# A change to a kernel

A Trainium2 kernel in raw Bass. Each change is traced through the code before it is run; then its result is given, and at the end why.

## The inputs

From the reference program:

~~~python
kernel_name = 'mk_gnn_preln_d2_gnn_r32_7ff68d'
~~~

The reference program's inputs, by name, type and shape:

~~~text
x: float32 [256, 512]
src: int32 [4352]
dst: int32 [4352]
L0_gnn_W: float32 [512, 512]
L0_gnn_b: float32 [512]
L0_gnn_diffusion_weights: float32 [4]
L1_gnn_W1: float32 [512, 2048]
L1_gnn_b1: float32 [2048]
L1_gnn_W2: float32 [2048, 512]
L1_gnn_b2: float32 [512]
~~~

## The kernel

This version passes the check below. Parts that the changes do not touch are left out, as marked.

~~~python
from contextlib import ExitStack
import concourse.bass as bass
from concourse import mybir
F32 = mybir.dt.float32
F32R = mybir.dt.float32r
BF16 = mybir.dt.bfloat16
I32 = mybir.dt.int32
ALU = mybir.AluOpType
ACT = mybir.ActivationFunctionType
AX = mybir.AxisListType
P = 128
EPS = 1e-5
NORM_FLOOR = 1e-12
GROUP = 64
TINY = 1e-30
def gnn_block(nc, x, src, dst, w, b, dw, w1, b1, w2, b2, out):
    N, D = x.shape
    E = src.shape[0]
    H = w1.shape[1]
    NT = N // P
    DT = D // P
    HT = H // P
    ET = E // P
    NG = D // GROUP
    UNIT = DT * D
    UPM = H // D
    PER = D // P
    PAIRS = ET // 2
    assert ET % 2 == 0
    ONEHOTS = 4
    GROUPS = [2] * ((PAIRS - 3) // 2) + [1] * (PAIRS - (PAIRS - 3) // 2 * 2)
    HALF = D // 2
    ZR = 3
    UNITS = 1 + 2 * UPM
    RAW = 3
    SLOTS = UNITS - 2
    slot = [u if u < SLOTS else u - SLOTS for u in range(UNITS)]
    with ExitStack() as ctx:
        def sb(name, shape, dt=F32):
            return ctx.enter_context(nc.sbuf_tensor(name, shape, dt))
        def sem(name):
            return ctx.enter_context(nc.semaphore(name))
        raw = sb("raw", [P, RAW, DT, D])
        wt_hi = sb("wt_hi", [P, SLOTS, DT, D], F32R)
        wt_lo = sb("wt_lo", [P, SLOTS, DT, D], F32R)
        x_sb = sb("x_sb", [P, NT, D])
        work = sb("work", [P, NT, D])
        temp = sb("temp", [P, NT, D])
        feat_hi = sb("feat_hi", [P, DT, N], F32R)
        feat_lo = sb("feat_lo", [P, DT, N], F32R)
        node_hi = sb("node_hi", [P, NT, D], F32R)
        node_lo = sb("node_lo", [P, NT, D], F32R)
        z_sb = sb("z_sb", [P, ZR, N])
        z_hi = sb("z_hi", [P, ZR, N], F32R)
        z_lo = sb("z_lo", [P, ZR, N], F32R)
        onehots = sb("onehots", [P, ONEHOTS, 2, N, 2], BF16)
        count_t = sb("count_t", [P, NT, N])
        both = temp[:, 1, :].rearrange("p (t n) -> p t n", n=N)
        m_t = sb("m_t", [P, NT, N], F32R)
        s_adj = sb("s_adj", [P, NT, N], F32R)
        poly_hi = sb("poly_hi", [P, NT, N], F32R)
        poly_lo = sb("poly_lo", [P, NT, N], F32R)
        b_hi = sb("b_hi", [P, NT, N], F32R)
        b_lo = sb("b_lo", [P, NT, N], F32R)
        column = sb("column", [P, N, 2], BF16)
        row = sb("row", [P, NT])
        eye = sb("eye", [P, NT, N])
        ones_r = sb("ones_r", [P, P], F32R)
        wi_hi = sb("wi_hi", [P, 3, P], F32R)
        wi_lo = sb("wi_lo", [P, 3, P], F32R)
# ... lines 71 to 84 left out
        dw_sb = sb("dw_sb", [P, 4])
# ... lines 86 to 88 left out
        minus_half = sb("minus_half", [P, NT])
        rstd = sb("rstd", [P, NT])
        shift = sb("shift", [P, NT])
        stats2 = sb("stats2", [P, NT, 6])
        mean_var2 = sb("mean_var2", [P, NT, 2])
        root2, inv2, inv2_dinv, newton_a, newton_b, scale2, shift2 = (
            sb(n, [P, NT]) for n in ("root2", "inv2", "inv2_dinv", "newton_a", "newton_b", "scale2",
                                     "shift2"))
        row_sum = sb("row_sum", [P, NT])
        r_inv = sb("r_inv", [P, NT])
        r_w3 = sb("r_w3", [P, NT])
        deg = sb("deg", [P, NT])
        dinv = sb("dinv", [P, NT])
        dinv_eye = work[:, 1, 0:N].rearrange("p (t n) -> p t n", n=P)
        dinv_row = sb("dinv_row", [P, N])
        norm = sb("norm", [P, 6, NT, NG])
        tiny = sb("tiny", [P, 1])
        eps = sb("eps", [P, 1])
        floor_scale = sb("floor_scale", [P, NT])
        deg_root = sb("deg_root", [P, NT])
        ps = [ctx.enter_context(nc.psum_tensor(f"bank{i}", [P, 512], F32)) for i in range(8)]
        ps_count = [ps[0], ps[1]]
        ps_h0t = [ps[2], ps[3]]
        ps_bias1 = ps[6][:, 0:HT]
        ps_q = [ps[4], ps[5]]
        ps_tr = [ps[6], ps[7]]
        ps_kp = [ps[2], ps[3]]
        ps_b = [ps[0], ps[1]]
        ps_deg = [ps[2][:, 384:386], ps[3][:, 384:386]]
        ps_dinv = ps[2][:, 0:N]
        ps_bq = [ps[6], ps[7]]
        ps_agg = [ps[0], ps[1], ps[2], ps[3]]
        ps_z = [ps[6], ps[7], ps[0]]
        ps_v = [ps[2], ps[3]]
        ps_out = [ps[4], ps[5]]
        ps_deg_root = ps[5][0:1, 0:N]
        ident = eye[:, 0, 0:P]
        w_eye = temp[:, 1, 0:3 * P].rearrange("p (k n) -> p k n", n=P)
        edges_in, dw_in, bias0_in, bias1_in, bias2_in = (
            sem(n) for n in ("edges_in", "dw_in", "bias0_in", "bias1_in", "bias2_in"))
        x_in = [sem(f"x_in{t}") for t in range(NT)]
        unit_in = [sem(f"unit_in{u}") for u in range(UNITS)]
        stored = sem("stored")
        w_eye_done = sem("w_eye_done")
        iota_done, consts_done, rstd_done, dinv_done, m_t_done, bias0_lo_done, bias2_lo_done = (
            sem(n) for n in ("iota_done", "consts_done", "rstd_done", "dinv_done", "m_t_done", "bias0_lo_done",
                             "bias2_lo_done"))
        deg_root_done, floor_scale_done = (
            sem(n) for n in ("deg_root_done", "floor_scale_done"))
        hi_done = [sem(f"hi_done{u}") for u in range(UNITS)]
        lo_done = [sem(f"lo_done{u}") for u in range(UNITS)]
        table_ready = sem("table_ready")
        count_t_done = [sem(f"count_t_done{t}") for t in range(NT)]
        poly_hi_done = [sem(f"poly_hi_done{t}") for t in range(NT)]
        h0_done, bias0_hi_done, bias1_done, h0t_hi_done, wi_hi_done = (
            sem(n) for n in ("h0_done", "bias0_hi_done", "bias1_done", "h0t_hi_done", "wi_hi_done"))
        b_hi_done, q_hi_done, relu_done, dinv_row_done, deg_root_hi_done, bias2_hi_done = (
            sem(n) for n in ("b_hi_done", "q_hi_done", "relu_done", "dinv_row_done", "deg_root_hi_done",
                             "bias2_hi_done"))
        root2_done, h1_hi_done, agg_hi_done, z_done, v_hi_done, square_done, root3_done = (
            sem(n) for n in ("root2_done", "h1_hi_done", "agg_hi_done", "z_done", "v_hi_done", "square_done",
                             "root3_done"))
        eye_done, var_done, shift_done, onehot_done, h0t_lo_done, s_done, r_done = (
            sem(n) for n in ("eye_done", "var_done", "shift_done", "onehot_done", "h0t_lo_done", "s_done", "r_done"))
        wi_lo_done, poly_lo_done, b_lo_done, q_lo_done, deg_done, dinv_eye_done = (
            sem(n) for n in ("wi_lo_done", "poly_lo_done", "b_lo_done", "q_lo_done", "deg_done", "dinv_eye_done"))
        x1_done, var2_done, shift2_done, h1_lo_done, agg_done, diag_r_done = (
            sem(n) for n in ("x1_done", "var2_done", "shift2_done", "h1_lo_done", "agg_done", "diag_r_done"))
        z_hi_done, z_lo_done, v_lo_done, sum_done, scaled_done, deg_root_lo_done, dve_own = (
            sem(n) for n in ("z_hi_done", "z_lo_done", "v_lo_done", "sum_done", "scaled_done",
                             "deg_root_lo_done", "dve_own"))
        tile_done = [sem(f"tile_done{t}") for t in range(NT)]
        agg_lo_done = [sem(f"agg_lo_done{c}") for c in range(DT)]
        counted, h0t_ps_done, bias1_ps_done, tr_ps_done, kp_ps_done, b_ps_done, q_ps_done = (
            sem(n) for n in ("counted", "h0t_ps_done", "bias1_ps_done", "tr_ps_done", "kp_ps_done", "b_ps_done",
                             "q_ps_done"))
        deg_ps_done, dinv_ps_done, deg_root_ps_done, bq_ps_done, agg_ps_done, z_ps_done, z_used, v_ps_done, out_ps_done = (
            sem(n) for n in ("deg_ps_done", "dinv_ps_done", "deg_root_ps_done", "bq_ps_done", "agg_ps_done", "z_ps_done", "z_used",
                             "v_ps_done", "out_ps_done"))
# ... lines 168 to 172 left out
        def unit_dram(u):
            return w_rows if u == 0 else w1_rows[u - 1] if u <= UPM else w2_rows[u - 1 - UPM]
        def w_part(part, c):
            return part[:, slot[0], c, :]
        def w1_part(part, c, j):
            return part[:, slot[1 + j // PER], c, (j % PER) * P:(j % PER + 1) * P]
        def w2_part(part, j):
            return part[:, slot[1 + UPM + j // PER], j % PER, :]
        def work_feat(c):
            return work[:].rearrange("p t d -> p (t d)")[:, c * N:(c + 1) * N]
        def agg_lo(eng, unit, c):
            eng.wait_ge(agg_hi_done, c + 1)
            unit.tensor_tensor(feat_lo[:, c, :], work_feat(c), feat_hi[:, c, :].bitcast(F32),
                               ALU.subtract).then_inc(agg_lo_done[c], 1)
        def split_waits(eng, u, part_done):
            if u == UNITS - 2:
                eng.wait_ge(q_ps_done, NT)
            if u == UNITS - 1:
                eng.wait_ge(z_ps_done, PER)
# ... lines 192 to 207 left out
        def _(pool):
            nc.gpsimd.iota(column[:], [[1, N], [0, 2]], base=0, channel_multiplier=0,
                           allow_small_or_imprecise_dtypes=True).then_inc(iota_done, 1)
            nc.gpsimd.iota(row[:], [[P, NT]], base=0, channel_multiplier=1,
                           allow_small_or_imprecise_dtypes=True).then_inc(iota_done, 1)
            nc.gpsimd.memset(minus_half[:], -0.5).then_inc(consts_done, 1)
            nc.gpsimd.memset(ones_r[:].bitcast(F32), 1.0).then_inc(consts_done, 1)
            nc.gpsimd.memset(tiny[:], TINY).then_inc(consts_done, 1)
            nc.gpsimd.memset(eps[:], EPS).then_inc(consts_done, 1)
            pool.wait_ge(dw_in, 16)
            pool.wait_ge(eye_done, NT)
            for k in range(3):
                nc.gpsimd.tensor_scalar(w_eye[:, k, :], ident, dw_sb[:, k:k + 1], 0.0, ALU.mult,
# ... lines 221 to 224 left out
            def split_lo(u, c):
                pool.wait_ge(hi_done[u], c + 1)
                split_waits(pool, u, lo_done)
                nc.gpsimd.tensor_tensor(wt_lo[:, slot[u], c, :], raw[:, u % RAW, c, :],
                                        wt_hi[:, slot[u], c, :].bitcast(F32), ALU.subtract).then_inc(lo_done[u], 1)
# ... lines 230 to 235 left out
            nc.gpsimd.tensor_tensor(bias0_lo, bias0, bias0_hi.bitcast(F32),
                                    ALU.subtract).then_inc(bias0_lo_done, 1)
            for c in range(DT):
                split_lo(1, c)
            pool.wait_ge(eye_done, NT)
            for t in range(NT):
                pool.wait_ge(count_t_done[t], 1)
                nc.gpsimd.tensor_tensor(m_t[:, t, :], count_t[:, t, :], eye[:, t, :], ALU.add).then_inc(m_t_done, 1)
            pool.wait_ge(deg_done, NT)
            nc.gpsimd.tensor_tensor(dinv[:], deg[:], minus_half[:], ALU.pow).then_inc(dinv_done, 1)
            pool.wait_ge(dinv_done, 1)
            nc.gpsimd.tensor_tensor(deg_root[:], deg[:], dinv[:], ALU.mult).then_inc(deg_root_done, 1)
            nc.gpsimd.tensor_scalar(floor_scale[:], dinv[:], 1.0 / NORM_FLOOR, 0.0, ALU.mult,
                                    ALU.add).then_inc(floor_scale_done, 1)
            for c in range(2):
                split_lo(3, c)
            pool.wait_ge(bias2_hi_done, 1)
            nc.gpsimd.tensor_tensor(bias2_lo, bias2[:], bias2_hi.bitcast(F32), ALU.subtract).then_inc(bias2_lo_done, 1)
            for c in range(2, DT):
                split_lo(3, c)
            for c in range(2):
                split_lo(4, c)
# ... lines 258 to 269 left out
        def _(act):
# ... lines 271 to 275 left out
            def split_hi(u, c):
                if c == 0:
                    act.wait_ge(unit_in[u], 16)
                    split_waits(act, u, hi_done)
                nc.scalar.activation(wt_hi[:, slot[u], c, :], raw[:, u % RAW, c, :], ACT.Copy).then_inc(hi_done[u], 1)
            act.wait_ge(consts_done, 2)
            nc.scalar.activation(ready[:], ones_r[:, 0:1].bitcast(F32), ACT.Sqrt).then_inc(table_ready, 1)
            act.wait_ge(w_eye_done, 3)
            nc.scalar.activation(wi_hi[:], w_eye, ACT.Copy).then_inc(wi_hi_done, 1)
            for c in range(2):
                split_hi(0, c)
# ... lines 287 to 302 left out
            act.wait_ge(bias1_ps_done, 1)
            nc.scalar.activation(bias1[:], ps_bias1, ACT.Copy).then_inc(bias1_done, 1)
            act.wait_ge(counted, PAIRS)
            nc.scalar.activation(count_t[:, 0, :], ps_count[0][:, 0:N], ACT.Copy).then_inc(count_t_done[0], 1)
            def q_hi(t):
                act.wait_ge(q_ps_done, t + 1)
                nc.scalar.activation(node_hi[:, t, :], ps_q[t][:], ACT.Copy).then_inc(q_hi_done, 1)
            act.wait_ge(r_done, 1)
            nc.scalar.activation(poly_hi[:, 0, :], s_adj[:, 0, :].bitcast(F32), ACT.Copy,
                                 scale=r_w3[:, 0:1]).then_inc(poly_hi_done[0], 1)
            q_hi(0)
            split_hi(2, 2)
            for t in range(NT):
# ... lines 316 to 332 left out
            split_hi(3, 2)
            act.wait_ge(deg_root_ps_done, 1)
            nc.scalar.activation(deg_root_hi, ps_deg_root, ACT.Copy).then_inc(deg_root_hi_done, 1)
            act.wait_ge(consts_done, 4)
            act.wait_ge(var2_done, 1)
            nc.scalar.activation(root2[:], mean_var2[:, :, 1], ACT.Sqrt, bias=eps[:]).then_inc(root2_done, 1)
            split_hi(3, 3)
            for t in range(NT):
                act.wait_ge(shift2_done, 1)
                for k in range(2):
                    at = slice(k * HALF, (k + 1) * HALF)
# ... lines 344 to 379 left out
        def _(dve):
            own = [0]
            def mine(ins):
                own[0] += 1
                ins.then_inc(dve_own, 1)
                return own[0]
            def after(ins):
                dve.wait_ge(dve_own, mine(ins))
            def split_lo(u, c):
                dve.wait_ge(hi_done[u], c + 1)
                nc.vector.tensor_tensor(wt_lo[:, slot[u], c, :], raw[:, u % RAW, c, :],
                                        wt_hi[:, slot[u], c, :].bitcast(F32), ALU.subtract).then_inc(lo_done[u], 1)
            dve.wait_ge(iota_done, 2)
            for t in range(NT):
                nc.vector.tensor_scalar(eye[:, t, :], column[:, :, 0], row[:, t:t + 1], None, ALU.is_equal).then_inc(eye_done, 1)
            dve.wait_ge(edges_in, 32)
            after(nc.vector.tensor_copy(edge_b[:].rearrange("p q s e -> p s q e"),
                                        edge_i[:].rearrange("p s (q e) -> p s q e", e=2)))
            def onehot(g):
                q, n = sum(GROUPS[:g]), GROUPS[g]
                if q + n > ONEHOTS:
                    dve.wait_ge(counted, q + n - ONEHOTS)
                full = [P, 2 * n, N, 2]
                nc.vector.tensor_tensor(
                    onehots[:, q % ONEHOTS:q % ONEHOTS + n].rearrange("p q s v e -> p (q s) v e"),
                    edge_b[:, q:q + n].rearrange("p q s e -> p (q s) e").unsqueeze(2).broadcast_to(full),
                    column[:].unsqueeze(1).broadcast_to(full), ALU.is_equal).then_inc(onehot_done, n)
# ... lines 407 to 422 left out
            for k in range(2):
                dve.wait_ge(h0t_hi_done, k + 1)
                nc.vector.tensor_tensor(feat_lo[:, 2 * k:2 * k + 2, :], ps_h0t[k][:].rearrange("p (c n) -> p c n", n=N),
                                        feat_hi[:, 2 * k:2 * k + 2, :].bitcast(F32), ALU.subtract).then_inc(h0t_lo_done, 1)
            dve.wait_ge(counted, PAIRS)
            nc.vector.tensor_copy(count_t[:, 1, :], ps_count[1][:, 0:N]).then_inc(count_t_done[1], 1)
            for t in range(NT):
                dve.wait_ge(tr_ps_done, t + 1)
                dve.wait_ge(count_t_done[t], 1)
                n_both = mine(nc.vector.tensor_tensor(both[:, t, :], ps_tr[t][:, 0:N], count_t[:, t, :], ALU.add))
            for t in range(NT):
                dve.wait_ge(dve_own, n_both - NT + 1 + t)
                nc.vector.scalar_tensor_tensor(out=s_adj[:, t, :], in0=both[:, t, :], scalar=1.0,
                                               in1=eye[:, t, :], op0=ALU.min, op1=ALU.add,
                                               accum_out=row_sum[:, t:t + 1]).then_inc(s_done, 1)
            dve.wait_ge(s_done, NT)
            after(nc.vector.reciprocal(r_inv[:], row_sum[:]))
            nc.vector.tensor_scalar(r_w3[:], r_inv[:], dw_sb[:, 3:4], None, ALU.mult).then_inc(r_done, 1)
            dve.wait_ge(r_done, 1)
            nc.vector.tensor_scalar(poly_hi[:, 1, :], s_adj[:, 1, :].bitcast(F32), r_w3[:, 1:2], None,
                                    ALU.mult).then_inc(poly_hi_done[1], 1)
            for t in range(NT):
                dve.wait_ge(poly_hi_done[t], 1)
                nc.vector.scalar_tensor_tensor(out=poly_lo[:, t, :], in0=s_adj[:, t, :].bitcast(F32),
                                               scalar=r_w3[:, t:t + 1], in1=poly_hi[:, t, :].bitcast(F32),
                                               op0=ALU.mult, op1=ALU.subtract).then_inc(poly_lo_done, 1)
            for t in range(NT):
                nc.vector.tensor_scalar(diag_r[:, t, :], ident, row_sum[:, t:t + 1], None, ALU.mult).then_inc(diag_r_done, 1)
            def q_lo(t):
                dve.wait_ge(q_hi_done, t + 1)
                nc.vector.tensor_tensor(node_lo[:, t, :], ps_q[t][:], node_hi[:, t, :].bitcast(F32),
                                        ALU.subtract).then_inc(q_lo_done, 1)
            q_lo(0)
            for t in range(NT):
                dve.wait_ge(poly_hi_done[t], 2)
                nc.vector.scalar_tensor_tensor(out=poly_lo[:, t, :], in0=ps_kp[t][:, 0:N], scalar=r_inv[:, t:t + 1],
                                               in1=poly_hi[:, t, :].bitcast(F32), op0=ALU.mult,
# ... lines 460 to 474 left out
            def x1(t):
                dve.wait_ge(relu_done, t + 1)
                nc.vector.tensor_tensor(x_sb[:, t, :], temp[:, t, :], x_sb[:, t, :], ALU.add).then_inc(x1_done, 1)
            def x1_stats(t):
                dve.wait_ge(x1_done, t + 1)
                return mine(nc.vector.bn_stats(stats2[:, t, :], x_sb[:, t, :]))
            def x1_norm(t):
                dve.wait_ge(shift2_done, 1)
                return mine(nc.vector.tensor_scalar(temp[:, t, :], x_sb[:, t, :], scale2[:, t:t + 1],
                                                    shift2[:, t:t + 1], ALU.mult, ALU.add))
            def h1_lo(t, n_norm):
                dve.wait_ge(dve_own, n_norm)
                for k in range(2):
                    at = slice(k * HALF, (k + 1) * HALF)
                    dve.wait_ge(h1_hi_done, 2 * t + k + 1)
                    nc.vector.scalar_tensor_tensor(out=node_lo[:, t, at], in0=temp[:, t, at], scalar=0.0,
                                                   in1=node_hi[:, t, at].bitcast(F32), op0=ALU.max,
                                                   op1=ALU.subtract).then_inc(h1_lo_done, 1)
            for t in range(NT):
                x1(t)
                n_stats = x1_stats(t)
            for t in range(NT):
                dve.wait_ge(dve_own, n_stats - NT + 1 + t)
                last = nc.vector.bn_aggr(mean_var2[:, t, :], stats2[:, t, :])
                if t < NT - 1:
                    n_moments = mine(last)
            last.then_inc(var2_done, 1)
            dve.wait_ge(deg_root_hi_done, 1)
            nc.vector.tensor_tensor(deg_root_lo, ps_deg_root, deg_root_hi.bitcast(F32),
                                    ALU.subtract).then_inc(deg_root_lo_done, 1)
            mean2, var2 = mean_var2[:, :, 0], mean_var2[:, :, 1]
            dve.wait_ge(root2_done, 1)
            after(nc.vector.reciprocal(inv2[:], root2[:]))
            dve.wait_ge(dve_own, n_moments)
            dve.wait_ge(var2_done, 1)
            n_a = mine(nc.vector.scalar_tensor_tensor(out=newton_a[:], in0=var2, scalar=EPS, in1=inv2[:],
                                                      op0=ALU.add, op1=ALU.mult))
            n_d = mine(nc.vector.tensor_tensor(inv2_dinv[:], inv2[:], dinv[:], ALU.mult))
            dve.wait_ge(dve_own, n_a)
            n_b = mine(nc.vector.scalar_tensor_tensor(out=newton_b[:], in0=newton_a[:], scalar=-0.5, in1=inv2[:],
                                                      op0=ALU.mult, op1=ALU.mult))
            dve.wait_ge(dve_own, max(n_b, n_d))
            after(nc.vector.scalar_tensor_tensor(out=scale2[:], in0=newton_b[:], scalar=1.5, in1=inv2_dinv[:],
                                                 op0=ALU.add, op1=ALU.mult))
            nc.vector.scalar_tensor_tensor(out=shift2[:], in0=mean2, scalar=-1.0, in1=scale2[:],
                                           op0=ALU.mult, op1=ALU.mult).then_inc(shift2_done, 1)
            n_norm0 = x1_norm(0)
            n_norm1 = x1_norm(1)
# ... lines 523 to 565 left out
        def _(pe):
            def product(bank, terms, done=None, start=True, stop=True):
                for i, (stationary, moving) in enumerate(terms):
                    last = nc.tensor.matmul(bank, stationary, moving, start=start and i == 0,
                                            stop=stop and i == len(terms) - 1)
                if done is not None:
                    last.then_inc(done, 1)
            def q_terms(t):
                at = slice(t * P, (t + 1) * P)
                return ([(feat_hi[:, c, at], w_part(wt_hi, c)) for c in range(DT)]
                        + [(feat_hi[:, c, at], w_part(wt_lo, c)) for c in range(DT)]
                        + [(ones_r[0:1, :], bias0_hi), (ones_r[0:1, :], bias0_lo)]
                        + [(feat_lo[:, c, at], w_part(wt_hi, c)) for c in range(DT)])
            terms = [q_terms(t) for t in range(NT)]
            LAST = len(terms[0])
            def q_part(t, first, end):
                product(ps_q[t][:], terms[t][first:end], q_ps_done if end == LAST else None, start=first == 0,
                        stop=end == LAST)
            for q in range(PAIRS):
                pe.wait_ge(onehot_done, q + 1)
                for e in range(2):
                    for s in range(NT):
# ... lines 588 to 608 left out
            q_part(0, 4, 8)
            pe.wait_ge(bias1_done, 1)
            for t in range(NT):
                for s in range(NT):
                    pe.wait_ge(count_t_done[s], 1)
                    last = nc.tensor.transpose(ps_tr[t][:, s * P:(s + 1) * P], count_t[:, s, t * P:(t + 1) * P], ident)
                last.then_inc(tr_ps_done, 1)
            pe.wait_ge(consts_done, 2)
            pe.wait_ge(bias0_lo_done, 1)
            pe.wait_ge(h0t_lo_done, 2)
            q_part(0, 8, LAST)
            def times_wi(banks, k, start):
                for m in range(NT):
                    for part in (wi_hi, wi_lo):
                        nc.tensor.matmul(banks[m][:, 0:N], part[:, k, :], s_adj[:, m, :], start=start and part is wi_hi,
                                         stop=False, skip_group_check=True)
            def times_poly(banks, poly_count, done):
                for c in range(NT):
                    pe.wait_ge(poly_lo_done, poly_count + c + 1)
                    for m in range(NT):
                        at = slice(m * P, (m + 1) * P)
                        for part in (poly_hi, poly_lo):
                            last = nc.tensor.matmul(banks[m][:, 0:N], s_adj[:, c, at], part[:, c, :], start=False,
                                                    stop=c == NT - 1 and part is poly_lo, skip_group_check=True)
                        if c == NT - 1:
                            last.then_inc(done, 1)
# ... lines 635 to 644 left out
                    nc.tensor.matmul(ps_b[m][:, m * P:(m + 1) * P], part[:, 0, :], diag_r[:, m, :], start=False,
                                     stop=False, skip_group_check=True)
            q_part(1, 8, 10)
            times_poly(ps_b, NT, b_ps_done)
            q_part(1, 10, LAST)
            pe.wait_ge(m_t_done, NT)
            for t in range(NT):
                product(ps_deg[t], [(m_t[:, s, t * P:(t + 1) * P], ones_r[:, 0:2]) for s in range(NT)], deg_ps_done)
            pe.wait_ge(b_lo_done, NT)
            pe.wait_ge(q_lo_done, NT)
            for t in range(NT):
                at = slice(t * P, (t + 1) * P)
                product(ps_bq[t][:], [(l[:, s, at], r[:, s, :]) for s in range(NT)
                                      for l, r in ((b_hi, node_hi), (b_lo, node_hi), (b_hi, node_lo))], bq_ps_done)
            pe.wait_ge(dinv_eye_done, NT)
            for t in range(NT):
                last = nc.tensor.matmul(ps_dinv[:, t * P:(t + 1) * P], ones_r[:].bitcast(F32), dinv_eye[:, t, :],
# ... lines 662 to 664 left out
            for t in range(NT):
                last = nc.tensor.matmul(ps_deg_root[:, t * P:(t + 1) * P], deg_root[:, t:t + 1], ident, start=True,
                                        stop=True)
            last.then_inc(deg_root_ps_done, 1)
            pe.wait_ge(deg_root_lo_done, 1)
            pe.wait_ge(bias2_lo_done, 1)
            for t in range(NT):
                at = slice(t * P, (t + 1) * P)
# ... lines 673 to 678 left out
                    product(ps_agg[c][:, 0:N], [(part[:, s, c * P:(c + 1) * P], m_t[:, s, :])
                                                for part in (node_hi, node_lo)],
                            agg_ps_done if s == NT - 1 else None, start=s == 0, stop=s == NT - 1)
            def hidden(j):
                pe.wait_ge(lo_done[1 + j // PER], DT)
                if j >= ZR:
                    pe.wait_ge(z_done, j - ZR + 1)
                for c in range(DT):
                    if j == 0:
                        pe.wait_ge(agg_lo_done[c], 1)
                    product(ps_z[j % ZR][:, 0:N], [(w1_part(l, c, j), r[:, c, :]) for l, r in
                                                   ((wt_hi, feat_hi), (wt_hi, feat_lo), (wt_lo, feat_hi))],
                            z_ps_done if c == DT - 1 else None, start=c == 0, stop=c == DT - 1)
            def project(j, t, done=None):
                pe.wait_ge(z_lo_done, j + 1)
                pe.wait_ge(lo_done[1 + UPM + j // PER], j % PER + 1)
                at = slice(t * P, (t + 1) * P)
                product(ps_v[t][:], [(l[:, j % ZR, at], w2_part(r, j))
                                     for l, r in ((z_hi, wt_hi), (z_lo, wt_hi), (z_hi, wt_lo))],
                        done, start=j == 0, stop=j == HT - 1)
            LAG = 2
            for j in range(HT):
                hidden(j)
                if j >= LAG:
                    project(j - LAG, 0)
                    project(j - LAG, 1, z_used)
            for t in range(NT):
                for j in range(HT - LAG, HT):
                    project(j, t, v_ps_done if j == HT - 1 else None)
# ... lines 708 to 714 left out
_INS = ['x', 'src', 'dst', 'L0_gnn_W', 'L0_gnn_b', 'L0_gnn_diffusion_weights', 'L1_gnn_W1', 'L1_gnn_b1', 'L1_gnn_W2',
        'L1_gnn_b2']
def kernel(**inputs):
# ... lines 718 to 723 left out
    for name in _INS:
        a = _np.ascontiguousarray(inputs[name])
        arrays[f"in_{name}"] = a
        args.append(nc.dram_tensor(f"in_{name}", a.shape, _mybir.dt.from_np(a.dtype), kind="ExternalInput").ap())
    out = nc.dram_tensor("out", inputs['x'].shape, _mybir.dt.float32, kind="ExternalOutput").ap()
# ... lines 729 to 732 left out
~~~

## The check

Each version is built for the chip and then run in the instruction-level simulator with its race detector on. The run must end, and the outputs must be finite and agree with the reference within bounds. A version can fail by a data race, a semaphore race, a deadlock, NaN or inf, wrong values, a read of memory that it has not written, or a refusal by the build. The simulator fills memory that was never written with NaN and refuses most reads of bytes that still belong to an earlier tile.

## Change 1, to the kernel above

~~~diff
--- before.py
+++ after.py
@@ -31,6 +31,8 @@
     GROUPS = [2] * ((PAIRS - 3) // 2) + [1] * (PAIRS - (PAIRS - 3) // 2 * 2)
     HALF = D // 2
     ZR = 3
+    WARM_START = 38
+    WARM_NORM = 24
     UNITS = 1 + 2 * UPM
     RAW = 3
     SLOTS = UNITS - 2
@@ -54,8 +56,7 @@
         z_hi = sb("z_hi", [P, ZR, N], F32R)
         z_lo = sb("z_lo", [P, ZR, N], F32R)
         onehots = sb("onehots", [P, ONEHOTS, 2, N, 2], BF16)
-        count_t = sb("count_t", [P, NT, N])
-        both = temp[:, 1, :].rearrange("p (t n) -> p t n", n=N)
+        count_r = sb("count_r", [P, NT, N], F32R)
         m_t = sb("m_t", [P, NT, N], F32R)
         s_adj = sb("s_adj", [P, NT, N], F32R)
         poly_hi = sb("poly_hi", [P, NT, N], F32R)
@@ -64,7 +65,8 @@
         b_lo = sb("b_lo", [P, NT, N], F32R)
         column = sb("column", [P, N, 2], BF16)
         row = sb("row", [P, NT])
-        eye = sb("eye", [P, NT, N])
+        eye_r = sb("eye_r", [P, NT, N], F32R)
+        eye = eye_r[:].bitcast(F32)
         ones_r = sb("ones_r", [P, P], F32R)
         wi_hi = sb("wi_hi", [P, 3, P], F32R)
         wi_lo = sb("wi_lo", [P, 3, P], F32R)
@@ -91,19 +93,18 @@
         shift = sb("shift", [P, NT])
         stats2 = sb("stats2", [P, NT, 6])
         mean_var2 = sb("mean_var2", [P, NT, 2])
-        root2, inv2, inv2_dinv, newton_a, newton_b, scale2, shift2 = (
-            sb(n, [P, NT]) for n in ("root2", "inv2", "inv2_dinv", "newton_a", "newton_b", "scale2",
-                                     "shift2"))
+        var_eps2, rstd2, scale2, shift2 = (
+            sb(n, [P, NT]) for n in ("var_eps2", "rstd2", "scale2", "shift2"))
         row_sum = sb("row_sum", [P, NT])
         r_inv = sb("r_inv", [P, NT])
-        r_w3 = sb("r_w3", [P, NT])
+        r_w3, r_w3_lo = (sb(n, [P, NT]) for n in ("r_w3", "r_w3_lo"))
+        r_w3_hi = sb("r_w3_hi", [P, NT], F32R)
         deg = sb("deg", [P, NT])
         dinv = sb("dinv", [P, NT])
         dinv_eye = work[:, 1, 0:N].rearrange("p (t n) -> p t n", n=P)
         dinv_row = sb("dinv_row", [P, N])
         norm = sb("norm", [P, 6, NT, NG])
         tiny = sb("tiny", [P, 1])
-        eps = sb("eps", [P, 1])
         floor_scale = sb("floor_scale", [P, NT])
         deg_root = sb("deg_root", [P, NT])
         ps = [ctx.enter_context(nc.psum_tensor(f"bank{i}", [P, 512], F32)) for i in range(8)]
@@ -113,16 +114,17 @@
         ps_q = [ps[4], ps[5]]
         ps_tr = [ps[6], ps[7]]
         ps_kp = [ps[2], ps[3]]
-        ps_b = [ps[0], ps[1]]
+        ps_b = [ps[6], ps[7]]
         ps_deg = [ps[2][:, 384:386], ps[3][:, 384:386]]
         ps_dinv = ps[2][:, 0:N]
-        ps_bq = [ps[6], ps[7]]
+        ps_bq = [ps[0], ps[1]]
         ps_agg = [ps[0], ps[1], ps[2], ps[3]]
         ps_z = [ps[6], ps[7], ps[0]]
         ps_v = [ps[2], ps[3]]
         ps_out = [ps[4], ps[5]]
         ps_deg_root = ps[5][0:1, 0:N]
         ident = eye[:, 0, 0:P]
+        ident_r = eye_r[:, 0, 0:P]
         w_eye = temp[:, 1, 0:3 * P].rearrange("p (k n) -> p k n", n=P)
         edges_in, dw_in, bias0_in, bias1_in, bias2_in = (
             sem(n) for n in ("edges_in", "dw_in", "bias0_in", "bias1_in", "bias2_in"))
@@ -130,24 +132,25 @@
         unit_in = [sem(f"unit_in{u}") for u in range(UNITS)]
         stored = sem("stored")
         w_eye_done = sem("w_eye_done")
-        iota_done, consts_done, rstd_done, dinv_done, m_t_done, bias0_lo_done, bias2_lo_done = (
-            sem(n) for n in ("iota_done", "consts_done", "rstd_done", "dinv_done", "m_t_done", "bias0_lo_done",
+        iota_done, consts_done, rstd_done, dinv_done, rstd2_done, bias0_lo_done, bias2_lo_done = (
+            sem(n) for n in ("iota_done", "consts_done", "rstd_done", "dinv_done", "rstd2_done", "bias0_lo_done",
                              "bias2_lo_done"))
         deg_root_done, floor_scale_done = (
             sem(n) for n in ("deg_root_done", "floor_scale_done"))
         hi_done = [sem(f"hi_done{u}") for u in range(UNITS)]
         lo_done = [sem(f"lo_done{u}") for u in range(UNITS)]
         table_ready = sem("table_ready")
-        count_t_done = [sem(f"count_t_done{t}") for t in range(NT)]
+        count_done = [sem(f"count_done{t}") for t in range(NT)]
         poly_hi_done = [sem(f"poly_hi_done{t}") for t in range(NT)]
         h0_done, bias0_hi_done, bias1_done, h0t_hi_done, wi_hi_done = (
             sem(n) for n in ("h0_done", "bias0_hi_done", "bias1_done", "h0t_hi_done", "wi_hi_done"))
         b_hi_done, q_hi_done, relu_done, dinv_row_done, deg_root_hi_done, bias2_hi_done = (
             sem(n) for n in ("b_hi_done", "q_hi_done", "relu_done", "dinv_row_done", "deg_root_hi_done",
                              "bias2_hi_done"))
-        root2_done, h1_hi_done, agg_hi_done, z_done, v_hi_done, square_done, root3_done = (
-            sem(n) for n in ("root2_done", "h1_hi_done", "agg_hi_done", "z_done", "v_hi_done", "square_done",
+        h1_hi_done, agg_hi_done, z_done, v_hi_done, square_done, root3_done = (
+            sem(n) for n in ("h1_hi_done", "agg_hi_done", "z_done", "v_hi_done", "square_done",
                              "root3_done"))
+        ones_done, m_t_done, r_hi_done = (sem(n) for n in ("ones_done", "m_t_done", "r_hi_done"))
         eye_done, var_done, shift_done, onehot_done, h0t_lo_done, s_done, r_done = (
             sem(n) for n in ("eye_done", "var_done", "shift_done", "onehot_done", "h0t_lo_done", "s_done", "r_done"))
         wi_lo_done, poly_lo_done, b_lo_done, q_lo_done, deg_done, dinv_eye_done = (
@@ -211,9 +214,7 @@
             nc.gpsimd.iota(row[:], [[P, NT]], base=0, channel_multiplier=1,
                            allow_small_or_imprecise_dtypes=True).then_inc(iota_done, 1)
             nc.gpsimd.memset(minus_half[:], -0.5).then_inc(consts_done, 1)
-            nc.gpsimd.memset(ones_r[:].bitcast(F32), 1.0).then_inc(consts_done, 1)
             nc.gpsimd.memset(tiny[:], TINY).then_inc(consts_done, 1)
-            nc.gpsimd.memset(eps[:], EPS).then_inc(consts_done, 1)
             pool.wait_ge(dw_in, 16)
             pool.wait_ge(eye_done, NT)
             for k in range(3):
@@ -237,10 +238,6 @@
                                     ALU.subtract).then_inc(bias0_lo_done, 1)
             for c in range(DT):
                 split_lo(1, c)
-            pool.wait_ge(eye_done, NT)
-            for t in range(NT):
-                pool.wait_ge(count_t_done[t], 1)
-                nc.gpsimd.tensor_tensor(m_t[:, t, :], count_t[:, t, :], eye[:, t, :], ALU.add).then_inc(m_t_done, 1)
             pool.wait_ge(deg_done, NT)
             nc.gpsimd.tensor_tensor(dinv[:], deg[:], minus_half[:], ALU.pow).then_inc(dinv_done, 1)
             pool.wait_ge(dinv_done, 1)
@@ -251,6 +248,8 @@
                 split_lo(3, c)
             pool.wait_ge(bias2_hi_done, 1)
             nc.gpsimd.tensor_tensor(bias2_lo, bias2[:], bias2_hi.bitcast(F32), ALU.subtract).then_inc(bias2_lo_done, 1)
+            pool.wait_ge(var2_done, 1)
+            nc.gpsimd.tensor_tensor(rstd2[:], var_eps2[:], minus_half[:], ALU.pow).then_inc(rstd2_done, 1)
             for c in range(2, DT):
                 split_lo(3, c)
             for c in range(2):
@@ -278,7 +277,7 @@
                     act.wait_ge(unit_in[u], 16)
                     split_waits(act, u, hi_done)
                 nc.scalar.activation(wt_hi[:, slot[u], c, :], raw[:, u % RAW, c, :], ACT.Copy).then_inc(hi_done[u], 1)
-            act.wait_ge(consts_done, 2)
+            act.wait_ge(ones_done, 1)
             nc.scalar.activation(ready[:], ones_r[:, 0:1].bitcast(F32), ACT.Sqrt).then_inc(table_ready, 1)
             act.wait_ge(w_eye_done, 3)
             nc.scalar.activation(wi_hi[:], w_eye, ACT.Copy).then_inc(wi_hi_done, 1)
@@ -303,13 +302,13 @@
             act.wait_ge(bias1_ps_done, 1)
             nc.scalar.activation(bias1[:], ps_bias1, ACT.Copy).then_inc(bias1_done, 1)
             act.wait_ge(counted, PAIRS)
-            nc.scalar.activation(count_t[:, 0, :], ps_count[0][:, 0:N], ACT.Copy).then_inc(count_t_done[0], 1)
+            nc.scalar.activation(count_r[:, 0, :], ps_count[0][:, 0:N], ACT.Copy).then_inc(count_done[0], 1)
             def q_hi(t):
                 act.wait_ge(q_ps_done, t + 1)
                 nc.scalar.activation(node_hi[:, t, :], ps_q[t][:], ACT.Copy).then_inc(q_hi_done, 1)
-            act.wait_ge(r_done, 1)
+            act.wait_ge(r_hi_done, 1)
             nc.scalar.activation(poly_hi[:, 0, :], s_adj[:, 0, :].bitcast(F32), ACT.Copy,
-                                 scale=r_w3[:, 0:1]).then_inc(poly_hi_done[0], 1)
+                                 scale=r_w3_hi[:, 0:1].bitcast(F32)).then_inc(poly_hi_done[0], 1)
             q_hi(0)
             split_hi(2, 2)
             for t in range(NT):
@@ -333,9 +332,6 @@
             split_hi(3, 2)
             act.wait_ge(deg_root_ps_done, 1)
             nc.scalar.activation(deg_root_hi, ps_deg_root, ACT.Copy).then_inc(deg_root_hi_done, 1)
-            act.wait_ge(consts_done, 4)
-            act.wait_ge(var2_done, 1)
-            nc.scalar.activation(root2[:], mean_var2[:, :, 1], ACT.Sqrt, bias=eps[:]).then_inc(root2_done, 1)
             split_hi(3, 3)
             for t in range(NT):
                 act.wait_ge(shift2_done, 1)
@@ -389,9 +385,10 @@
                 dve.wait_ge(hi_done[u], c + 1)
                 nc.vector.tensor_tensor(wt_lo[:, slot[u], c, :], raw[:, u % RAW, c, :],
                                         wt_hi[:, slot[u], c, :].bitcast(F32), ALU.subtract).then_inc(lo_done[u], 1)
+            nc.vector.memset(ones_r[:].bitcast(F32), 1.0).then_inc(ones_done, 1)
             dve.wait_ge(iota_done, 2)
             for t in range(NT):
-                nc.vector.tensor_scalar(eye[:, t, :], column[:, :, 0], row[:, t:t + 1], None, ALU.is_equal).then_inc(eye_done, 1)
+                nc.vector.tensor_scalar(eye_r[:, t, :], column[:, :, 0], row[:, t:t + 1], None, ALU.is_equal).then_inc(eye_done, 1)
             dve.wait_ge(edges_in, 32)
             after(nc.vector.tensor_copy(edge_b[:].rearrange("p q s e -> p s q e"),
                                         edge_i[:].rearrange("p s (q e) -> p s q e", e=2)))
@@ -425,27 +422,24 @@
                 nc.vector.tensor_tensor(feat_lo[:, 2 * k:2 * k + 2, :], ps_h0t[k][:].rearrange("p (c n) -> p c n", n=N),
                                         feat_hi[:, 2 * k:2 * k + 2, :].bitcast(F32), ALU.subtract).then_inc(h0t_lo_done, 1)
             dve.wait_ge(counted, PAIRS)
-            nc.vector.tensor_copy(count_t[:, 1, :], ps_count[1][:, 0:N]).then_inc(count_t_done[1], 1)
+            nc.vector.tensor_copy(count_r[:, 1, :], ps_count[1][:, 0:N]).then_inc(count_done[1], 1)
             for t in range(NT):
                 dve.wait_ge(tr_ps_done, t + 1)
-                dve.wait_ge(count_t_done[t], 1)
-                n_both = mine(nc.vector.tensor_tensor(both[:, t, :], ps_tr[t][:, 0:N], count_t[:, t, :], ALU.add))
-            for t in range(NT):
-                dve.wait_ge(dve_own, n_both - NT + 1 + t)
-                nc.vector.scalar_tensor_tensor(out=s_adj[:, t, :], in0=both[:, t, :], scalar=1.0,
+                nc.vector.scalar_tensor_tensor(out=s_adj[:, t, :], in0=ps_tr[t][:, 0:N], scalar=1.0,
                                                in1=eye[:, t, :], op0=ALU.min, op1=ALU.add,
                                                accum_out=row_sum[:, t:t + 1]).then_inc(s_done, 1)
             dve.wait_ge(s_done, NT)
             after(nc.vector.reciprocal(r_inv[:], row_sum[:]))
-            nc.vector.tensor_scalar(r_w3[:], r_inv[:], dw_sb[:, 3:4], None, ALU.mult).then_inc(r_done, 1)
-            dve.wait_ge(r_done, 1)
-            nc.vector.tensor_scalar(poly_hi[:, 1, :], s_adj[:, 1, :].bitcast(F32), r_w3[:, 1:2], None,
+            nc.vector.tensor_scalar(r_w3_hi[:], r_inv[:], dw_sb[:, 3:4], None, ALU.mult).then_inc(r_hi_done, 1)
+            n_w3 = mine(nc.vector.tensor_scalar(r_w3[:], r_inv[:], dw_sb[:, 3:4], None, ALU.mult))
+            dve.wait_ge(r_hi_done, 1)
+            nc.vector.tensor_scalar(poly_hi[:, 1, :], s_adj[:, 1, :].bitcast(F32), r_w3_hi[:, 1:2].bitcast(F32), None,
                                     ALU.mult).then_inc(poly_hi_done[1], 1)
-            for t in range(NT):
-                dve.wait_ge(poly_hi_done[t], 1)
-                nc.vector.scalar_tensor_tensor(out=poly_lo[:, t, :], in0=s_adj[:, t, :].bitcast(F32),
-                                               scalar=r_w3[:, t:t + 1], in1=poly_hi[:, t, :].bitcast(F32),
-                                               op0=ALU.mult, op1=ALU.subtract).then_inc(poly_lo_done, 1)
+            dve.wait_ge(dve_own, n_w3)
+            after(nc.vector.tensor_tensor(r_w3_lo[:], r_w3[:], r_w3_hi[:].bitcast(F32), ALU.subtract))
+            for t in range(NT):
+                nc.vector.tensor_scalar(poly_lo[:, t, :], s_adj[:, t, :].bitcast(F32), r_w3_lo[:, t:t + 1], None,
+                                        ALU.mult).then_inc(poly_lo_done, 1)
             for t in range(NT):
                 nc.vector.tensor_scalar(diag_r[:, t, :], ident, row_sum[:, t:t + 1], None, ALU.mult).then_inc(diag_r_done, 1)
             def q_lo(t):
@@ -453,6 +447,9 @@
                 nc.vector.tensor_tensor(node_lo[:, t, :], ps_q[t][:], node_hi[:, t, :].bitcast(F32),
                                         ALU.subtract).then_inc(q_lo_done, 1)
             q_lo(0)
+            for t in range(NT):
+                dve.wait_ge(count_done[t], 1)
+                nc.vector.tensor_tensor(m_t[:, t, :], ps_count[t][:, 0:N], eye[:, t, :], ALU.add).then_inc(m_t_done, 1)
             for t in range(NT):
                 dve.wait_ge(poly_hi_done[t], 2)
                 nc.vector.scalar_tensor_tensor(out=poly_lo[:, t, :], in0=ps_kp[t][:, 0:N], scalar=r_inv[:, t:t + 1],
@@ -479,9 +476,8 @@
                 dve.wait_ge(x1_done, t + 1)
                 return mine(nc.vector.bn_stats(stats2[:, t, :], x_sb[:, t, :]))
             def x1_norm(t):
-                dve.wait_ge(shift2_done, 1)
-                return mine(nc.vector.tensor_scalar(temp[:, t, :], x_sb[:, t, :], scale2[:, t:t + 1],
-                                                    shift2[:, t:t + 1], ALU.mult, ALU.add))
+                return mine(nc.vector.tensor_scalar(temp[:, t, :], x_sb[:, t, :], mean_var2[:, t, 0:1],
+                                                    scale2[:, t:t + 1], ALU.subtract, ALU.mult))
             def h1_lo(t, n_norm):
                 dve.wait_ge(dve_own, n_norm)
                 for k in range(2):
@@ -495,28 +491,16 @@
                 n_stats = x1_stats(t)
             for t in range(NT):
                 dve.wait_ge(dve_own, n_stats - NT + 1 + t)
-                last = nc.vector.bn_aggr(mean_var2[:, t, :], stats2[:, t, :])
-                if t < NT - 1:
-                    n_moments = mine(last)
-            last.then_inc(var2_done, 1)
+                n_moments = mine(nc.vector.bn_aggr(mean_var2[:, t, :], stats2[:, t, :]))
+            dve.wait_ge(dve_own, n_moments)
+            nc.vector.tensor_scalar(var_eps2[:], mean_var2[:, :, 1], EPS, None, ALU.add).then_inc(var2_done, 1)
             dve.wait_ge(deg_root_hi_done, 1)
             nc.vector.tensor_tensor(deg_root_lo, ps_deg_root, deg_root_hi.bitcast(F32),
                                     ALU.subtract).then_inc(deg_root_lo_done, 1)
-            mean2, var2 = mean_var2[:, :, 0], mean_var2[:, :, 1]
-            dve.wait_ge(root2_done, 1)
-            after(nc.vector.reciprocal(inv2[:], root2[:]))
-            dve.wait_ge(dve_own, n_moments)
-            dve.wait_ge(var2_done, 1)
-            n_a = mine(nc.vector.scalar_tensor_tensor(out=newton_a[:], in0=var2, scalar=EPS, in1=inv2[:],
-                                                      op0=ALU.add, op1=ALU.mult))
-            n_d = mine(nc.vector.tensor_tensor(inv2_dinv[:], inv2[:], dinv[:], ALU.mult))
-            dve.wait_ge(dve_own, n_a)
-            n_b = mine(nc.vector.scalar_tensor_tensor(out=newton_b[:], in0=newton_a[:], scalar=-0.5, in1=inv2[:],
-                                                      op0=ALU.mult, op1=ALU.mult))
-            dve.wait_ge(dve_own, max(n_b, n_d))
-            after(nc.vector.scalar_tensor_tensor(out=scale2[:], in0=newton_b[:], scalar=1.5, in1=inv2_dinv[:],
-                                                 op0=ALU.add, op1=ALU.mult))
-            nc.vector.scalar_tensor_tensor(out=shift2[:], in0=mean2, scalar=-1.0, in1=scale2[:],
+            dve.wait_ge(rstd2_done, 1)
+            n_scale = mine(nc.vector.tensor_tensor(scale2[:], rstd2[:], dinv[:], ALU.mult))
+            dve.wait_ge(dve_own, n_scale)
+            nc.vector.scalar_tensor_tensor(out=shift2[:], in0=mean_var2[:, :, 0], scalar=-1.0, in1=scale2[:],
                                            op0=ALU.mult, op1=ALU.mult).then_inc(shift2_done, 1)
             n_norm0 = x1_norm(0)
             n_norm1 = x1_norm(1)
@@ -581,6 +565,11 @@
             def q_part(t, first, end):
                 product(ps_q[t][:], terms[t][first:end], q_ps_done if end == LAST else None, start=first == 0,
                         stop=end == LAST)
+            def keep_warm(bank, count):
+                for _ in range(count):
+                    nc.tensor.matmul(bank[:, 0:P], ones_r[:], ones_r[:], start=True, stop=True)
+            pe.wait_ge(ones_done, 1)
+            keep_warm(ps_q[0], WARM_START)
             for q in range(PAIRS):
                 pe.wait_ge(onehot_done, q + 1)
                 for e in range(2):
@@ -609,11 +598,14 @@
             q_part(0, 4, 8)
             pe.wait_ge(bias1_done, 1)
             for t in range(NT):
+                pe.wait_ge(count_done[t], 1)
+                nc.tensor.matmul(ps_tr[t][:, 0:N], ident_r, count_r[:, t, :], start=True, stop=False,
+                                 skip_group_check=True)
                 for s in range(NT):
-                    pe.wait_ge(count_t_done[s], 1)
-                    last = nc.tensor.transpose(ps_tr[t][:, s * P:(s + 1) * P], count_t[:, s, t * P:(t + 1) * P], ident)
+                    pe.wait_ge(count_done[s], 1)
+                    last = nc.tensor.matmul(ps_tr[t][:, s * P:(s + 1) * P], count_r[:, s, t * P:(t + 1) * P], ident_r,
+                                            start=False, stop=s == NT - 1, skip_group_check=True)
                 last.then_inc(tr_ps_done, 1)
-            pe.wait_ge(consts_done, 2)
             pe.wait_ge(bias0_lo_done, 1)
             pe.wait_ge(h0t_lo_done, 2)
             q_part(0, 8, LAST)
@@ -622,9 +614,10 @@
                     for part in (wi_hi, wi_lo):
                         nc.tensor.matmul(banks[m][:, 0:N], part[:, k, :], s_adj[:, m, :], start=start and part is wi_hi,
                                          stop=False, skip_group_check=True)
-            def times_poly(banks, poly_count, done):
+            def times_poly(banks, before, done):
                 for c in range(NT):
-                    pe.wait_ge(poly_lo_done, poly_count + c + 1)
+                    pe.wait_ge(poly_hi_done[c], before + 1)
+                    pe.wait_ge(poly_lo_done, before * NT + c + 1)
                     for m in range(NT):
                         at = slice(m * P, (m + 1) * P)
                         for part in (poly_hi, poly_lo):
@@ -645,17 +638,19 @@
                     nc.tensor.matmul(ps_b[m][:, m * P:(m + 1) * P], part[:, 0, :], diag_r[:, m, :], start=False,
                                      stop=False, skip_group_check=True)
             q_part(1, 8, 10)
-            times_poly(ps_b, NT, b_ps_done)
+            times_poly(ps_b, 1, b_ps_done)
             q_part(1, 10, LAST)
             pe.wait_ge(m_t_done, NT)
             for t in range(NT):
                 product(ps_deg[t], [(m_t[:, s, t * P:(t + 1) * P], ones_r[:, 0:2]) for s in range(NT)], deg_ps_done)
-            pe.wait_ge(b_lo_done, NT)
-            pe.wait_ge(q_lo_done, NT)
-            for t in range(NT):
-                at = slice(t * P, (t + 1) * P)
-                product(ps_bq[t][:], [(l[:, s, at], r[:, s, :]) for s in range(NT)
-                                      for l, r in ((b_hi, node_hi), (b_lo, node_hi), (b_hi, node_lo))], bq_ps_done)
+            for s in range(NT):
+                pe.wait_ge(b_lo_done, s + 1)
+                pe.wait_ge(q_lo_done, s + 1)
+                for t in range(NT):
+                    at = slice(t * P, (t + 1) * P)
+                    product(ps_bq[t][:], [(l[:, s, at], r[:, s, :]) for l, r in
+                                          ((b_hi, node_hi), (b_lo, node_hi), (b_hi, node_lo))],
+                            bq_ps_done if s == NT - 1 else None, start=s == 0, stop=s == NT - 1)
             pe.wait_ge(dinv_eye_done, NT)
             for t in range(NT):
                 last = nc.tensor.matmul(ps_dinv[:, t * P:(t + 1) * P], ones_r[:].bitcast(F32), dinv_eye[:, t, :],
@@ -666,6 +661,7 @@
                 last = nc.tensor.matmul(ps_deg_root[:, t * P:(t + 1) * P], deg_root[:, t:t + 1], ident, start=True,
                                         stop=True)
             last.then_inc(deg_root_ps_done, 1)
+            keep_warm(ps_z[0], WARM_NORM)
             pe.wait_ge(deg_root_lo_done, 1)
             pe.wait_ge(bias2_lo_done, 1)
             for t in range(NT):
@@ -679,16 +675,19 @@
                     product(ps_agg[c][:, 0:N], [(part[:, s, c * P:(c + 1) * P], m_t[:, s, :])
                                                 for part in (node_hi, node_lo)],
                             agg_ps_done if s == NT - 1 else None, start=s == 0, stop=s == NT - 1)
+            def hidden_high(j, c):
+                product(ps_z[j % ZR][:, 0:N], [(w1_part(part, c, j), feat_hi[:, c, :]) for part in (wt_hi, wt_lo)],
+                        start=c == 0, stop=False)
+            def hidden_low(j, c):
+                product(ps_z[j % ZR][:, 0:N], [(w1_part(wt_hi, c, j), feat_lo[:, c, :])],
+                        z_ps_done if c == DT - 1 else None, start=False, stop=c == DT - 1)
             def hidden(j):
                 pe.wait_ge(lo_done[1 + j // PER], DT)
-                if j >= ZR:
-                    pe.wait_ge(z_done, j - ZR + 1)
+                pe.wait_ge(z_done, j - ZR + 1)
                 for c in range(DT):
-                    if j == 0:
-                        pe.wait_ge(agg_lo_done[c], 1)
-                    product(ps_z[j % ZR][:, 0:N], [(w1_part(l, c, j), r[:, c, :]) for l, r in
-                                                   ((wt_hi, feat_hi), (wt_hi, feat_lo), (wt_lo, feat_hi))],
-                            z_ps_done if c == DT - 1 else None, start=c == 0, stop=c == DT - 1)
+                    hidden_high(j, c)
+                for c in range(DT):
+                    hidden_low(j, c)
             def project(j, t, done=None):
                 pe.wait_ge(z_lo_done, j + 1)
                 pe.wait_ge(lo_done[1 + UPM + j // PER], j % PER + 1)
@@ -696,12 +695,21 @@
                 product(ps_v[t][:], [(l[:, j % ZR, at], w2_part(r, j))
                                      for l, r in ((z_hi, wt_hi), (z_lo, wt_hi), (z_hi, wt_lo))],
                         done, start=j == 0, stop=j == HT - 1)
+            pe.wait_ge(lo_done[1], DT)
+            for c in range(DT):
+                pe.wait_ge(agg_hi_done, c + 1)
+                for j in range(ZR):
+                    hidden_high(j, c)
+            for j in range(ZR):
+                for c in range(DT):
+                    pe.wait_ge(agg_lo_done[c], 1)
+                    hidden_low(j, c)
             LAG = 2
-            for j in range(HT):
-                hidden(j)
-                if j >= LAG:
-                    project(j - LAG, 0)
-                    project(j - LAG, 1, z_used)
+            for j in range(LAG, HT):
+                if j >= ZR:
+                    hidden(j)
+                project(j - LAG, 0)
+                project(j - LAG, 1, z_used)
             for t in range(NT):
                 for j in range(HT - LAG, HT):
                     project(j, t, v_ps_done if j == HT - 1 else None)
~~~

### Trace

1. The diff, in order.
 - WARM_START 38 and WARM_NORM 24 are added.
 - `count_t` becomes `count_r` (F32R), and `both` goes away.
 - `eye` becomes a bitcast of `eye_r`.
 - The norm temporaries shrink to `var_eps2`, `rstd2`, `scale2`, `shift2`. `r_w3_hi` and `r_w3_lo` are new, and `eps` is gone.
 - `ps_b` moves to banks 6,7 and `ps_bq` to banks 0,1.
 - Semaphores: `rstd2_done`, `count_done`, `ones_done`, `r_hi_done` are new; `root2_done` is gone.
 - Pool loses the `ones_r` and `eps` memsets and `m_t`, and gains the `rstd2` pow.
 - ACT loses `root2`, waits on `ones_done` and `r_hi_done`, and scales by `r_w3_hi`.
 - DVE gains the ones memset, a direct `s_adj`, the r split, `m_t` from PSUM, and the new norm chain.
 - PE gains warm matmuls, a matmul form of `ps_tr`, new `times_poly` waits, s-outer `ps_bq`, and a reordered hidden layer.

2. Constants. `consts_done` now gets two increments, minus_half and tiny. The printed waits of 2 (ACT, PE) and 4 (ACT) are all removed. Does ACT still have tiny before a later use? Pool writes tiny before the `w_eye` instructions, and ACT runs `act.wait_ge(w_eye_done, 3)`. On each Q7 core the share of tiny precedes its share of `w_eye`, and an increment needs all cores. That orders it. The use of tiny and any other `consts_done` wait are left out (kernel).

3. `ones_r`. DVE memsets it first and increments `ones_done`. PE waits for 1 before the first warm matmul and ACT waits for 1 before `ready`. The operands are 128x128 F32R, and the output is `ps[4][:, 0:128]`. Bank 4 is next used by `q_part(0, ...)`, whose first matmul has start true. No engine reads the warm values, and PE matmuls complete in order.

4. `eye_r`. DVE writes it as F32R from is_equal, so it holds exact 0 and 1. `ident` is its F32 view and `ident_r` the F32R view. The bytes are the same, and the small tiles added are balanced by those removed.

5. `ps_tr`. For t=0, PE waits `count_done[0]`. It multiplies by the identity with start over 256 columns of bank 6, giving rows of block 0. With s=0 it adds count[0, block 0] transposed to columns 0:128. With s=1, after `count_done[1]`, it adds count[1, block 0] transposed to 128:256. The start clears and sets the bits for all 256 columns, so the start=False writes accumulate. t=1 does the same in bank 7. The result is count plus its transpose, as `both` was. Small integer counts pass F32R unchanged. Bank 6 held `ps_bias1`; `pe.wait_ge(bias1_done, 1)` stands before it.

6. `s_adj`. DVE reads bank 6 after `tr_ps_done` 1 while PE writes bank 7, a different bank. It has one PSUM input and one SBUF input. It no longer reads counts, so the lost `count_t_done` wait has nothing to guard.

7. The r split. `r_w3_hi` increments `r_hi_done`. `r_w3` returns `n_w3`, which is waited for before the subtraction, and `after` guards `r_w3_lo`. `s_adj` values are 0, 1 or 2, so s*r_hi is exact in F32R and poly_lo = s*r_lo holds the remainder. `poly_lo` no longer waits on `poly_hi`. Can PE read `poly_hi` too early? `pe.wait_ge(poly_hi_done[c], before + 1)` is new: 1 on the first call, 2 on the second. `poly_lo_done` needs before*2+c+1: 1,2 then 3,4, the former numbers. The first call's line is left out (kernel); an argument of 0 means the same in both versions.

8. `poly_hi_done[1]` takes its first increment from DVE and, if ACT makes the second as for tile 0, that one follows `kp_ps_done`. PE reaches that only after seeing `poly_hi_done[1]` >= 1. Thus the wait for 2 has one meaning. No printed line still waits on `r_done`.

9. `m_t` reads `ps_count[t]`, banks 0 and 1. Who else touches them? ACT's copy of bank 0 is finished by `count_done[0]`; the copy of bank 1 is DVE's own. The next PE writer would be `ps_b`, but that is now in banks 6,7. `ps_bq` comes after `pe.wait_ge(m_t_done, NT)`. Without the bank swap this would have been an overwrite; with it, the order holds.

10. `ps_b` in 6,7. Its products use `s_adj` of both tiles, so `s_done` 2 must precede them (the wait is in left-out lines), and `s_done` is also the completion of the `ps_tr` reads. PE passes `b_lo_done` 1 and 2 inside the bq loop before it writes bank 6 in `keep_warm(ps_z[0], 24)`. The body of `b_lo` is left out (kernel); its name and the hi/lo pattern make it follow `b_hi`.

11. `ps_bq` with s outer. s=0 starts both banks 0 and 1; s=1 adds and stops, giving two increments of `bq_ps_done`. The groups interleave in separate banks, so neither clears the other's bits. Stationary `b_hi[:, s, at]` needs only block s, matching the waits of s+1.

12. Can DVE and PE block each other? DVE at `m_t` needs only the counts. PE's second `times_poly` needs `poly_lo_done` 3,4, which come after `m_t`. PE's `m_t_done` wait comes later still. No cycle.

13. The norm chain. Both bn_aggr are `mine` and are waited for through `n_moments`; then `var_eps2` increments `var2_done`. Pool waits for it and raises to -0.5 with the same pow form as `dinv`. Before that wait Pool has finished `dinv`, `deg_root`, `floor_scale`, two chunks of unit 3 and `bias2_lo`. The remaining unit 3 chunks feed `hidden`. DVE's path to `var2_done` needs relu and bq, none of which need those chunks. No cycle shows.

14. DVE computes `scale2`, waits for `n_scale`, then `shift2`. `x1_norm` computes (x - mean)*scale2, and both scalars are already complete. It therefore needs no `shift2_done`; ACT still waits for that. The value equals x*scale2 + shift2 up to rounding, and `h1_lo` still subtracts the actual `node_hi`.

15. Hidden layer. First c=0 needs `agg_hi_done` 1, then writes banks 6, 7 and 0. Bank 0 is also `ps_agg[0]`: has its reader finished? `agg_lo` reads `work_feat(c)` in SBUF, so the aggregate is evacuated to `work` first, and `agg_hi_done` follows that (producer lines left out, kernel). Bank 0 is then free. c=3 ends the high products, and `ps_agg` 1 to 3 are not touched by z.

16. The lows: for each j, c=0..3 wait `agg_lo_done[c]`, with stop and `z_ps_done` at c=3. So `z_ps_done` is 1, 2, 3 for j=0,1,2. The three high and low terms match the old set. The loop then runs j=2: project(0). j=3: hidden(3) after `z_done` 1, project(1). The last trip HT-1 does hidden, then project(HT-3). That is the former order, and the reuse of slot 1 after `z_ps_done` >= PER still follows hidden(PER-1).

17. `ps_bq` reads against `ps_agg` writes in banks 0,1: agg needs `h1_lo`, which needs both bn_aggr, hence both `relu_done`. That orders both banks.

18. Weighing. No printed line gives a fault. The riskiest new access is the DVE read of `ps_count` for `m_t` long after counting, closed by `ps_b` leaving banks 0,1 and by `pe.wait_ge(m_t_done, NT)`. Next comes the early write of bank 0 by hidden_high(2, 0), closed by `pe.wait_ge(agg_hi_done, c + 1)`. The remaining doubt is in left-out lines. The forecast is that the version should pass.

Verdict before the run: it passes the check (chance of passing: 84 in 100).

### Result

The version passed the check.

## Why change 1 passed

A near version failed with a data race:

~~~text
RaceCondition: Single-core race (core 0)
READ(poly_hi) without proper synchronization with prior op WRITE(poly_hi) which is Activation instruction #25, but this READ is only synchronized with Activation instructions through #24.
Prior Instruction I-225 : ACT Activation wait:S[r_hi_done]>=1 out=[dt.float32r@poly_hi_set:[[512, 128], [1, 256]]] in=[dt.float32@s_adj_set:[[512, 128], [1, 256]], 0, dt.float32@r_w3_hi_set:[[2, 128], [1, 1]], 0] func=ActivationFunctionType.Copy  update:S[poly_hi_done0]++1
[cut]
~~~

From that version to this one:

~~~diff
--- before.py
+++ after.py
@@ -615,7 +615,8 @@
                         nc.tensor.matmul(banks[m][:, 0:N], part[:, k, :], s_adj[:, m, :], start=start and part is wi_hi,
                                          stop=False, skip_group_check=True)
-            def times_poly(banks, poly_count, done):
+            def times_poly(banks, before, done):
                 for c in range(NT):
-                    pe.wait_ge(poly_lo_done, poly_count + c + 1)
+                    pe.wait_ge(poly_hi_done[c], before + 1)
+                    pe.wait_ge(poly_lo_done, before * NT + c + 1)
                     for m in range(NT):
                         at = slice(m * P, (m + 1) * P)
@@ -638,5 +639,5 @@
                                      stop=False, skip_group_check=True)
             q_part(1, 8, 10)
-            times_poly(ps_b, NT, b_ps_done)
+            times_poly(ps_b, 1, b_ps_done)
             q_part(1, 10, LAST)
             pe.wait_ge(m_t_done, NT)
~~~

The easiest place to break is PE's read of `poly_hi[:, 0, :]`. ACT writes it with `scale=r_w3_hi[:, 0:1].bitcast(F32)`. Before the change, DVE built `poly_lo` from `poly_hi` after `dve.wait_ge(poly_hi_done[t], 1)`, so PE's wait on `poly_lo_done` also covered ACT's write. Now the first `poly_lo` is `s_adj` times `r_w3_lo`. It neither reads `poly_hi` nor waits for ACT, so `poly_lo_done` at 1 or 2 no longer says anything about ACT's write of `poly_hi[:, 0, :]`.

The passing version adds `pe.wait_ge(poly_hi_done[c], before + 1)`: at least 1 for the first product and 2 for the second. The near version lacks it. Its message names I-225, the ACT write of `poly_hi` that increments `poly_hi_done0`, with the read synchronized only through Activation #24. The reader is cut off; likely it is the PE matmul in `times_poly`, whose waits are what the fix changes.

The counts of the `poly_lo_done` wait stay the same: `before * NT + c + 1` gives 3 and 4 for `before` = 1, as `NT + c + 1` did. The deciding rule, that engines are ordered only through semaphores, is in the Trainium skill's architecture overview, and the message applies it. The near version on a chip was not run.

The trace in hindsight. Step 7 decided it: it noticed that `poly_lo` stopped waiting on `poly_hi`, asked whether PE could read too early, and closed it with the new `poly_hi_done[c]` wait. Its values 1 then 2, and 1,2 then 3,4, recount correctly. Step 18 ranked the `m_t` read of the count banks and the early bank 0 write as riskier than this place. Steps 2, 7, 8, 10 and 15 leaned partly on left-out lines: other constant waits, the first `times_poly` call, the second `poly_hi` write, `b_lo`, and the aggregate's evacuation. The pass settles for the checker that these order correctly in this version; it does not settle them for the chip.

To carry over. When a low part is recomputed without reading the high part, check every consumer that waited only on the low part's semaphore, because that wait no longer covers the high part's writer on another engine.
